# A change to a kernel

A Trainium2 kernel in raw Bass. Each change is traced through the code before it is run; then its result is given, and at the end why.

## The inputs

From the reference program:

~~~python
kernel_name = 'mk_gnn_resnorm_d1_gnn_r8_1e477b'
_drawn_inputs = setup_inputs
def setup_inputs(seed: int=0):
    np.random.seed(seed)
    _w = jnp.asarray
    def _rec_inputs():
        import jax
        import jax.numpy as jnp
        _gk = jax.random.key(seed)
        x = -8.776e-05 + 1 * jax.random.normal(jax.random.fold_in(_gk, 1), (1250, 512), jnp.float32)
        _s = jax.random.randint(jax.random.fold_in(_gk, 2), (10000,), 0, 1250, jnp.int32)
        _d = jax.random.randint(jax.random.fold_in(_gk, 3), (10000,), 0, 1250, jnp.int32)
        _loop = jnp.arange(1250, dtype=jnp.int32)
        src = jnp.concatenate([_s, _d, _loop])
        dst = jnp.concatenate([_d, _s, _loop])
        _o = jnp.argsort(dst, stable=True)
        src = src[_o]
        dst = dst[_o]
        return (x, src, dst)
    x, src, dst = _rec_inputs()
    def _L0_gnn_setup():
        import jax, jax.numpy as jnp
        import numpy as np
        N_NODES = 1250
        IN_F = 512
        OUT_F = 512
        N_EDGES = 20000
        GRID_SIZE = 5
        SPLINE_ORDER = 3
        ALPHA = 0.2
        def _grid():
            step = 2.0 / GRID_SIZE
            return jnp.arange(-SPLINE_ORDER, GRID_SIZE + SPLINE_ORDER + 1, dtype=jnp.float32) * step - 1.0
        def _b_splines(x, grid):
            x = x[..., None]
            bases = ((x >= grid[:-1]) & (x < grid[1:])).astype(x.dtype)
            for p in range(1, SPLINE_ORDER + 1):
                left = (x - grid[:-(p + 1)]) / (grid[p:-1] - grid[:-(p + 1)]) * bases[..., :-1]
                right = (grid[p + 1:] - x) / (grid[p + 1:] - grid[1:-p]) * bases[..., 1:]
                bases = left + right
            return bases
        key = jax.random.key(seed)
        k1, k2, k3, k4, k5, k6 = jax.random.split(key, 6)
        h = jax.random.normal(k1, (N_NODES, IN_F), dtype=jnp.float32)
        edge_index = jax.random.randint(k2, (2, N_EDGES), 0, N_NODES, dtype=jnp.int64)
        xav = float(np.sqrt(2.0 / (IN_F + OUT_F))) * 1.414
        W = jax.random.normal(k3, (IN_F, OUT_F), dtype=jnp.float32) * xav
        a = jax.random.normal(k4, (2 * OUT_F, 1), dtype=jnp.float32) * float(np.sqrt(2.0 / (2 * OUT_F + 1)))
        base_w = jax.random.normal(k5, (OUT_F, IN_F), dtype=jnp.float32) * xav
        n_coef = GRID_SIZE + SPLINE_ORDER
        spline_w = jax.random.normal(k6, (OUT_F, IN_F, n_coef), dtype=jnp.float32) * 0.1
        return {'h': h, 'W': W, 'a': a, 'base_w': base_w, 'spline_w': spline_w, 'edge_index': edge_index}
    _L0_gnn_all = _L0_gnn_setup()
    _L0_gnn_in = {k: v for k, v in _L0_gnn_all.items() if k in ('W', 'a', 'base_w', 'spline_w')}
    del _L0_gnn_all
    return {'x': x, 'src': src, 'dst': dst, 'L0_gnn_W': _L0_gnn_in['W'], 'L0_gnn_a': _L0_gnn_in['a'], 'L0_gnn_base_w': _L0_gnn_in['base_w'], 'L0_gnn_spline_w': _L0_gnn_in['spline_w']}
def setup_inputs(seed=0):
    import zlib
    import numpy as np
    out = dict(_drawn_inputs(seed))
    spreads = {}
    factors = {}
    for name, (base, spread) in spreads.items():
        noise = np.random.default_rng([zlib.crc32(name.encode()), seed]).standard_normal(out[name].shape)
        drawn = base * np.exp(spread * noise) if base else spread * noise
        out[name] = jnp.asarray(drawn.astype(out[name].dtype))
    for name, factor in factors.items():
        out[name] = (out[name] * factor).astype(out[name].dtype)
    return out
~~~

## The kernel

This version passes the check below. Parts that the changes do not touch are left out, as marked.

~~~python
import math
from contextlib import ExitStack
import concourse.bass as bass
from concourse import mybir
N = 1250
F = 512
NC = 168
NBLK = NC // 2
NCP = 176
NT = 10
RP = 1280
LASTP = N - 128 * (NT - 1)
DW = 50
ND = N // DW
CW = DW * NT
LW = 32
LND = RP // LW
MV = LW * NT
TB = 8
NB = NC // TB
# ... lines 21 to 33 stand in the diff
    lo, hi = max(middle(t) - REACH[t // TB], 0), min(middle(t) + REACH[t // TB], ND * CW)
    return [(w, max(lo, CW * w), min(hi, CW * w + CW)) for w in range(lo // CW, (hi - 1) // CW + 1)]
FIRST_TILE = [min(t for t in range(NV) if w in [p[0] for p in stretches(t)]) for w in range(ND)]
LAST_TILE = [max(t for t in range(NV) if w in [p[0] for p in stretches(t)]) for w in range(ND)]
NP = 8
RINGED = (3, 5, 7, 9, 11, 13)
SLOT = 5120
HALF, NEXT, BEGUN = 512, 880, 500
ALU = mybir.AluOpType
ACT = mybir.ActivationFunctionType
AX = mybir.AxisListType
F32 = mybir.dt.float32
F16 = mybir.dt.float16
BF16 = mybir.dt.bfloat16
# ... lines 48 to 59 stand in the diff
        def sb(name, shape, dt=F32):
            return ctx.enter_context(nc.sbuf_tensor(name, shape, dt))
        def sem(name):
            return ctx.enter_context(nc.semaphore(name))
        PS = ctx.enter_context(nc.psum_tensor("PS", [128, 8, 512], F32))
        ident = sb("ident", [128, 128])
        im = sb("im", [128, MV], F16)
# ... lines 67 to 74 stand in the diff
        lplace = sb("lplace", [128, LND, 2])
        r_size = sb("r_size", [1, 5], U16)
        tile_of = sb("tile_of", [128, 2])
        bound = sb("bound", [128, 2, 2])
        bend = sb("bend", [128, 2, 2])
        outside = sb("outside", [128, 3, 2])
# ... lines 81 to 83 left out
        most = sb("most", [8, 1])
        limit = sb("limit", [1, 5, 4])
        turns = sb("turns", [1, 2])
        half = sb("half", [128, 1])
        av = sb("av", [128, 4, 2])
        wa = sb("wa", [128, 4, 2])
        bias = sb("bias", [128, 2 * NP + 2])
        s_part = sb("s_part", [128, NT])
        tmax = sb("tmax", [128, NT])
# ... lines 93 to 95 left out
        den = sb("den", [128, 2, NT])
        den0 = sb("den0", [128, 2])
        st = sb("st", [128, 5, 6])
        mv = sb("mv", [128, 5, 2])
        sd = sb("sd", [128, 5])
        nb = sb("nb", [128, 5])
        eps = sb("eps", [128, 1])
        arena = sb("arena", [128, 39 * SLOT // 4])
        base = nc.sbuf_base - 39 * SLOT
        def at(name, slot, shape, dt=F32, off=0):
            return nc.alloc_sbuf_tensor_at(name, shape, dt, offset=base + slot * SLOT + off)
        xh = at("xh", 0, [128, NT, F], F32R)
        trow = at("trow", 4, [128, RP])
        t_row = nc.dram_tensor("t_row", (2, RP), F32)
# ... lines 110 to 118 stand in the diff
        pl = at("pl", 26, [128, 3, NT, 128], F32R)
        yr = at("yr", 29, [128, 2, F])
        W4 = 4 * F * 2
        R = 23 * SLOT
        scrap = at("scrap", 0, [128, RP], BF16, R + 11 * W4 + 2048)
        ex = at("ex", 33, [128, 3, RP])
        wt = at("wt", 29, [128, 4, F])
        ei = at("ei", 31, [128, 2, NCP], I32)
# ... lines 127 to 133 stand in the diff
        left_key = at("left_key", 36, [128, NCP, 2], F32, 2816)
        NSR, NWS, NWR, NLR = 3, 3, 3, 3
        v_at = (12, 13, 14), (10, 11, 8), (5, 6, 7)
        vset = [[at(f"v{s}{k}", slot, [128, RP]) for k, slot in enumerate(v_at[s])] for s in range(3)]
        s_at = (33, 35), (4, 9), (34, 36)
        sh, sl = ([at(f"s{j}{k}", s_at[k][j], [128, RP], F32R) for k in range(NSR)] for j in range(2))
# ... lines 140 to 144 left out
        wl = [at(f"wl{k}", 0, [128, 2, F], F32R, o) for k, o in enumerate(l_at)]
        xr = at("xr", 17, [128, 5, F])
        s_edge, s_dn, s_w, s_xt, s_xh, s_xr, s_out = (sem(f"s_{n}") for n in (
            "edge", "dn", "w", "xt", "xh", "xr", "out"))
        s_xa = [sem(f"s_xa{i}") for i in range(2)]
        s_wr = [sem(f"s_wr{i}") for i in range(NWR)]
# ... lines 151 to 160 stand in the diff
             "lk", "by_mk", "off", "by", "sq", "neg", "war", "wa", "srow", "trow", "scol", "cnt", "hole", "gentle", "ex", "phi", "ya", "ev", "abs", "q2", "a2",
             "silu", "shi", "root", "fina"))
        (s_rt, s_war_p, s_wa_p, s_sr, s_sc, s_tb, s_ct, s_ovp, s_t, s_agg, s_back, s_unit, s_tile) = (
            sem(f"t_{n}") for n in (
                "rt", "war", "wa", "sr", "sc", "tb", "ct", "ovp", "t", "agg", "back", "unit", "tile"))
        units = [(g, h, q) for g in range(2) for h in range(2) for q in range(NP + 1)]
        NU = len(units)
        HU = NU // 2
        ring = [u for u in range(NU) if u % HU in RINGED]
        kept = [v for v in range(HU) if v not in RINGED]
        spl = [u for u in range(NU) if units[u][2]]
# ... lines 172 to 185 stand in the diff
            return min(TB * b + TB, NV)
        def taken(w):
            return next(k + 1 for k, (v, n) in enumerate(TAKEN) if v <= w < v + n)
        def within(v, lo, hi):
            return nc.s_assert_within(v, lo, hi, skip_runtime_bounds_check_because=CLAMPED)
        def loaded(e, table, lo, hi, least, most):
            _, v = nc.values_load_multi_w_load_instructions(
# ... lines 193 to 235 left out
        def _(e):
# ... lines 237 to 292 left out
        @block.gpsimd
        def _(e):
            e.iota(im[:, :], [[1, MV]], base=-MV // 2, channel_multiplier=0,
                   allow_small_or_imprecise_dtypes=True).then_inc(s_setup, 1)
            e.iota(mid[:, :], [[PER_BATCH, NCP // TB], [PER_TILE, TB]], base=MID, channel_multiplier=0,
# ... lines 298 to 303 stand in the diff
            e.affine_select(out=ident[:, :], in_=ident[:, :], compare_op=ALU.not_equal, fill=1.0, base=0,
                            pattern=[[-1, 128]], channel_multiplier=1).then_inc(s_setup, 1)
            e.memset(xh[:, NT - 1, :].bitcast(F32), 0.0).then_inc(s_setup, 1)
# ... lines 307 to 312 stand in the diff
                   allow_small_or_imprecise_dtypes=True).then_inc(s_setup, 1)
            e.iota(way[:, 1, :], [[1, 2]], base=1, channel_multiplier=2,
                   allow_small_or_imprecise_dtypes=True).then_inc(s_setup, 1)
            for p in range(NP):
                e.memset(bias[:, p:p + 1], 5.5 - (p + 2)).then_inc(s_setup, 1)
            for p in range(NP):
                e.memset(bias[:, NP + p:NP + p + 1], 0.5 ** 0.5 * (5.5 - (p + 2))).then_inc(s_setup, 1)
            e.memset(bias[:, 2 * NP:2 * NP + 1], 2.0 * (1 / 6) ** 0.5).then_inc(s_setup, 1)
            e.iota(lplace[:, :, :], [[MV, LND], [0, 2]], base=MV // 2, channel_multiplier=0,
                   allow_small_or_imprecise_dtypes=True).then_inc(s_setup, 1)
# ... lines 323 to 326 left out
            m.then_inc(s_setup, 1)
            e.wait_ge(s_w, 32)
            e.wait_ge(s_setup, SETUP["rest"])
            e.dma_start(xh[:, 0:NT - 1, :], x[0:1152, :].rearrange("(w p) i -> p w i", p=128)).then_inc(s_xh, 16)
            e.dma_start(xh[0:LASTP, NT - 1, :], x[1152:N, :]).then_inc(s_xh, 16)
            for part, (lo, hi) in enumerate(zip(ADDED, ADDED[1:] + (NT - 1,))):
                e.wait_ge(s_neg, NT if hi == NT - 1 else hi)
                e.dma_start(xl[:, lo:hi, :], x[128 * lo:128 * hi, :].rearrange("(w p) i -> p w i", p=128), accum_op=ALU.add
                            ).then_inc(s_xa[min(part, 1)], 16)
            e.dma_start(xl[0:LASTP, NT - 1, :], x[1152:N, :], accum_op=ALU.add).then_inc(s_xa[1], 16)
            for u in range(NU):
                if u >= NWS:
                    e.wait_ge(*unit_used(u - NWS))
                    e.wait_ge(s_wlo, lows(u - NWS))
                elif u == 0:
                    e.wait_ge(s_agg, 1)
                elif u == 2:
                    e.wait_ge(s_agg, NT)
# ... lines 345 to 368 stand in the diff
            m.then_inc(s_reach, 1)
            e.memset(C[:, :, N:RP], 0).then_inc(s_reach, 1)
            e.memset(top[:, 0:LW], -BIG).then_inc(s_touch, 1)
            t = tile_of[0:NBLK, :]
            e.wait_ge(s_setup, SETUP["tile"])
            e.tensor_scalar(bend[0:NBLK, 0, :], t, -HALFWAY, None, ALU.add).then_inc(s_bound, 1)
            e.tensor_scalar(bound[0:NBLK, 0, :], t, STEP, MID - 0.875, ALU.mult, ALU.add).then_inc(s_bound, 1)
            e.tensor_scalar(bound[0:NBLK, 1, :], t, STEP, MID - 0.875 - NT, ALU.mult, ALU.add).then_inc(s_bound, 1)
            e.wait_ge(s_bound, 1)
            e.scalar_tensor_tensor(out=bend[0:NBLK, 1, :], in0=bend[0:NBLK, 0, :], scalar=(NARROW - WIDE) / HALFWAY ** 2,
                                   in1=bend[0:NBLK, 0, :], op0=ALU.mult, op1=ALU.mult).then_inc(s_bound, 1)
            e.wait_ge(s_bound, 4)
            e.scalar_tensor_tensor(out=bound[0:NBLK, 1, :], in0=bend[0:NBLK, 1, :], scalar=WIDE, in1=bound[0:NBLK, 1, :],
                                   op0=ALU.add, op1=ALU.add).then_inc(s_bound, 1)
            e.tensor_scalar(bend[0:NBLK, 1, :], bend[0:NBLK, 1, :], WIDE, None, ALU.add).then_inc(s_bound, 1)
            e.wait_ge(s_bound, 6)
            e.tensor_tensor(bound[0:NBLK, 0, :], bound[0:NBLK, 0, :], bend[0:NBLK, 1, :], ALU.subtract
                            ).then_inc(s_bound, 1)
            e.wait_ge(s_edge, 16)
            e.tensor_scalar(et[:, 0, :], ei[:, 0, :], 7, None, ALU.arith_shift_right).then_inc(s_bits, 1)
            e.tensor_scalar(et[:, 1, :], ei[:, 0, :], 127, None, ALU.bitwise_and).then_inc(s_bits, 1)
            e.wait_ge(s_bits, 1)
            e.scalar_tensor_tensor(out=left_col[:, :], in0=ei[:, 1, :], scalar=float(NT), in1=et[:, 0, :],
# ... lines 392 to 400 stand in the diff
                e.tensor_reduce(mm[0:NBLK, 1, :], dn[0:NBLK, :, :], AX.X, ALU.max).then_inc(s_tab, 1)
            def left_tiles():
                e.wait_ge(s_tab, 2)
                e.wait_ge(s_bound, 7)
                for v in range(2):
                    e.scalar_tensor_tensor(out=outside[0:NBLK, v, :], in0=mm[0:NBLK, v, :], scalar=float(NT),
                                           in1=bound[0:NBLK, v, :], op0=ALU.mult, op1=(ALU.is_lt, ALU.is_gt)[v]
                                           ).then_inc(s_tab, 1)
                e.tensor_scalar(block_of[0:NBLK, :, :], mm[0:NBLK, :, :], 5, None, ALU.arith_shift_right
                                ).then_inc(s_tab, 1)
            def left_any():
                e.wait_ge(s_tab, 4)
                e.tensor_tensor(outside[0:NBLK, 2, :], outside[0:NBLK, 0, :], outside[0:NBLK, 1, :], ALU.max
                                ).then_inc(s_tab, 1)
            def left_ends():
                f = outside[0:NBLK, 2, :]
                e.wait_ge(s_tab, 6)
                e.wait_ge(s_setup, SETUP["up"])
                e.tensor_tensor(ends[0:NBLK, 0:2, :], way[0:NBLK, :, :], f.unsqueeze(1).broadcast_to([NBLK, 2, 2]),
                                ALU.mult).then_inc(s_tab, 1)
                e.scalar_tensor_tensor(out=ends[0:NBLK, 2, :], in0=block_of[0:NBLK, 0, :], scalar=float(LND), in1=f,
                                       op0=ALU.subtract, op1=ALU.mult, reverse0=True).then_inc(s_tab, 1)
                e.scalar_tensor_tensor(out=ends[0:NBLK, 3, :], in0=block_of[0:NBLK, 1, :], scalar=1.0, in1=f,
                                       op0=ALU.add, op1=ALU.mult).then_inc(s_tab, 1)
            def most_of_tiles():
                e.wait_ge(s_rt, 1)
                e.tensor_reduce(most[:, :], PS[0:8, 7, 128:128 + NBLK], AX.X, ALU.max).then_inc(s_tab, 1)
            def most_of_halves():
                e.wait_ge(s_rt, 2)
                e.tensor_reduce(limit[:, 0, :], PS[0:1, 7, 256:264].rearrange("p (k j) -> p k j", j=2), AX.X, ALU.max
                                ).then_inc(s_tab, 1)
            def left_none():
                e.wait_ge(s_tab, 11)
                e.wait_ge(s_setup, SETUP["limits"])
                e.tensor_tensor(limit[:, 4, :], limit[:, 0, :], limit[:, 1, :], ALU.mult).then_inc(s_tab, 1)
                e.tensor_scalar(turns[:, 0:1], limit[:, 0, 0:1], 0.0, None, ALU.is_equal).then_inc(s_tab, 1)
            def left_limits():
                e.wait_ge(s_tab, 12)
                e.tensor_tensor(limit[:, 4, :], limit[:, 4, :], limit[:, 2, :], ALU.add).then_inc(s_tab, 1)
                e.wait_ge(s_tab, 14)
                e.scalar_tensor_tensor(out=limit[:, 4, :], in0=limit[:, 3, :], scalar=turns[:, 0:1], in1=limit[:, 4, :],
                                       op0=ALU.mult, op1=ALU.add).then_inc(s_tab, 1)
            first_tile, first_block, after_block = (limit[:, 4, k:k + 1] for k in (0, 2, 3))
            def left_numbers():
                e.wait_ge(s_tab, 15)
                ends_of = limit[:, 4, :].rearrange("p (k j) -> p k j", j=2)
                sizes = r_size[:, 0:4].rearrange("p (k j) -> p k j", j=2)
                e.tensor_copy(sizes[:, :, 0], ends_of[:, :, 0]).then_inc(s_tab, 1)
                e.tensor_tensor(sizes[:, :, 1], ends_of[:, :, 1], ends_of[:, :, 0], ALU.subtract).then_inc(s_tab, 1)
                e.tensor_tensor(turns[:, 1:2], after_block, first_block, ALU.subtract).then_inc(s_tab, 1)
            def left_table():
                e.wait_ge(s_tab, 18)
                e.scalar_tensor_tensor(out=r_size[:, 4:5], in0=limit[:, 4, 1:2], scalar=first_tile, in1=turns[:, 1:2],
                                       op0=ALU.subtract, op1=ALU.mult).then_inc(s_tab, 1)
            def left_inside():
                e.wait_ge(s_sq, 1)
                e.wait_ge(s_reach, 2)
                e.tensor_tensor(left_in[:, :], left_sq[:, :], reach_col[:, :], ALU.is_lt).then_inc(s_left, 1)
            def left_keys():
                e.wait_ge(s_left, 1)
# ... lines 461 to 496 stand in the diff
                            (0, NC), (1, NC + 1), (0, LND - 1), (1, LND), (1, LND * NC))))
            def greatest_of(j, d, k):
                return e.tensor_tensor_reduce(out=scrap[:, d], in0=trow[:, d], in1=Z[:, j, d], scale=1.0,
                                              scalar=-BIG, op0=ALU.subtract, op1=ALU.max, accum_out=top[:, k:k + 1])
            def marks(w0, w1, j0=0, j1=NT):
# ... lines 502 to 511 left out
            e.wait_ge(s_left, 2)
            with e.Fori(0, tiles) as j:
# ... lines 514 to 517 left out
                with e.Fori(within(n0, 0, LND * NC), within(n1, 1, LND * NC)) as n:
                    w = within(n + start, 0, LND - 1)
                    d = bass.ds(w * LW, LW)
                    e.tensor_tensor(kk[:, :, :], left_key[:, bass.ds(tile, 1), :], lplace[:, bass.ds(w, 1), :],
                                    ALU.subtract).then_inc(s_ovk, 1)
# ... lines 523 to 570 left out
            def small(j):
# ... lines 572 to 584 left out
            def weigh(j, p=0):
                lo, hi = pieces(j)[p]
# ... lines 587 to 692 left out
            def scale(w):
# ... lines 694 to 718 left out
            for u in range(4, NU + 1):
# ... lines 720 to 731 left out
                if 5 < w <= 10:
                    scale(w - 6)
            for w in range(5, NT):
                residual(w)
                moments(w)
                scale(w)
        @block.scalar
# ... lines 739 to 774 stand in the diff
                e.mul(strow[0:98, 1, :], PS[0:98, 6, 0:384], SLOPE).then_inc(s_srow, 1)
            def evacuate_counts(w, n):
                ps = PS[:, w % 6:w % 6 + n, 0:CW].rearrange("p w (b a) -> p a w b", a=NT)
                c, z = (t[:, :, DW * w:DW * (w + n)].rearrange("p a (w b) -> p a w b", w=n) for t in (C, Z))
                e.wait_ge(s_ct, LAST_TILE[w + n - 1] + 1)
                e.copy(c, ps).then_inc(s_cnt, 1)
                if w >= MARKED:
                    return
                if w == 0:
                    e.wait_ge(s_setup, SETUP["bigb"])
                e.activation(z, ps, ACT.Relu, bias=bias[:, 2 * NP + 1:2 * NP + 2], scale=-BIG).then_inc(s_hole, 1)
            def minus_x(k):
# ... lines 787 to 817 stand in the diff
                              PS[:, 6 + k % 2, lo // 64:hi // 64].rearrange("p (j a) -> p j a", a=2)[:, :, 0], SLOPE - 1
                              ).then_inc(s_scol, 1)
            for k in range(len(NEGATIVE_AT), NT):
                minus_x(k)
            def grow(j, p=0):
                lo, hi = pieces(j)[p]
                b = ex[:, j % 3, lo:hi]
                if (j, p) != (0, 0):
                    e.wait_ge(s_z, upto(j, p) - 1)
                e.wait_ge(s_small, smalls(j + 1))
                e.activation(b, b, ACT.Exp, bias=sm[:, 1, j:j + 1]).then_inc(s_ex, 1)
# ... lines 829 to 835 left out
            def normalise(j):
                e.wait_ge(s_agg, j + 1)
                e.wait_ge(s_rden, j + 1)
                if j >= 2:
                    e.wait_ge(s_back, j - 1)
                e.mul(yr[:, j % 2, :], PS[:, 5 + j % 2, :], den[:, 1, j:j + 1]).then_inc(s_ya, 1)
            def evacuate(j):
                e.wait_ge(s_back, j + 1)
                e.copy(xt[:, :, 128 * j:128 * j + 128], PS[:, 7, :].rearrange("p (f r) -> p f r", f=4)).then_inc(s_ev, 1)
# ... lines 845 to 881 left out
            def scale(w):
# ... lines 883 to 932 left out
        def _(e):
# ... lines 934 to 942 left out
            def w_times_a(c):
                if c == 0:
                    e.wait_ge(s_w, 32)
                    e.matmul(PS[:, 6, 0:128], nought[:, 0:128], nought[:, 0:128], start=True, stop=True)
                for k in range(4):
                    m = e.matmul(PS[32 * k:32 * k + 2, 6, 0:128], av[:, c, :], wt[:, c, 128 * k:128 * k + 128],
                                 start=(c == 0), stop=(c == 3))
                if c == 3:
                    m.then_inc(s_war_p, 1)
# ... lines 952 to 960 left out
            def st_rows(it):
                if it == 0:
                    e.wait_ge(s_wa, 1)
                    e.wait_ge(s_xt, 16)
                    e.wait_ge(s_setup, SETUP["xpad"])
                    e.matmul(PS[:, 6, 0:384], nought[:, 0:128], nought[:, 0:384], start=True, stop=True)
                for k, (lo, hi) in enumerate(TCH):
                    m = e.matmul(PS[32 * k:32 * k + 2, 6, 0:hi - lo], wa[:, it, :], xt0[:, it, lo:hi], start=(it == 0),
                                 stop=(it == 3))
                if it == 3:
                    m.then_inc(s_sr, 1)
            def s_column():
                e.wait_ge(s_srow, 2)
                e.wait_ge(s_tab, 11)
# ... lines 975 to 981 left out
                    m.then_inc(s_sc, 1)
            def cleared(w):
                e.matmul(PS[:, w % 6, 0:CW], nought[:, 0:128], nought[:, 0:CW], start=True, stop=False)
            def keep_warm(n):
                for k in range(n):
                    e.matmul(PS[:, 6, 0:CW], nought[:, 0:128], nought[:, 0:CW], start=True, stop=True)
# ... lines 988 to 1023 stand in the diff
                    left = loaded(e, r_size, 4, 5, 1, LND * NC)[0]
            e.wait_ge(s_scol, 4)
            with e.Fori(0, left) as n:
                e.wait_ge(s_ovm, n + 1)
                e.nop(nofuse=True)
                e.matmul(PS[:, 7, 0:MV], one_still[:, 0, :], one_moving[:, 0, :], start=True, stop=True
                         ).then_inc(s_ovp, 1)
            def turn(j, p=0):
                a, b = blocks(j, p)
                e.wait_ge(s_p, upto(j, p))
                if b == NT:
                    e.wait_ge(s_setup, SETUP["wpad"])
                if j >= 2:
                    e.wait_ge(s_plo, upto(j - 2, len(pieces(j - 2)) - 1))
                for k in range(a, b):
                    if j and k == 8:
                        e.wait_ge(s_plo, upto(j - 1, len(pieces(j - 1)) - 1))
# ... lines 1041 to 1094 left out
            def product(u, ic, tl):
# ... lines 1096 to 1098 left out
                first = h == 0 and q == 0 and ic == 0
# ... lines 1100 to 1106 left out
                hi, lo = whole_parts(sh, u), whole_parts(sl, u)
# ... lines 1108 to 1162 left out
~~~

## The check

Each version is built for the chip and then run in the instruction-level simulator with its race detector on. The run must end, and the outputs must be finite and agree with the reference within bounds. A version can fail by a data race, a semaphore race, a deadlock, NaN or inf, wrong values, a read of memory that it has not written, or a refusal by the build. The simulator fills memory that was never written with NaN and refuses most reads of bytes that still belong to an earlier tile.

## Change 1, to the kernel above

~~~diff
--- before.py
+++ after.py
@@ -21,13 +21,31 @@
 NV = NC - 1
 NOWHERE = 1255
 RB = 4
-BY_SCALAR, BY_TOO = 3, 12
+BY_SCALAR = 5
+SINGLE = (0, BY_SCALAR, NB - 3, NB - 2, NB - 1)
+LANES = 8
 MID, PER_TILE, PER_BATCH = 45, 75, 602
 WIDE, NARROW = 158.0, 90.0
 STEP, HALFWAY = 75.25, (NC - 1) / 2
 def reach(t):
     return WIDE - (WIDE - NARROW) * ((t - HALFWAY) / HALFWAY) ** 2
-REACH = [2 * math.ceil(max(reach(t) + 1 for t in range(TB * b, TB * b + TB)) / 2) for b in range(NB)]
+def groups():
+    found, b = [], 0
+    while b < NB:
+        n = 1 if b in SINGLE or b + 1 in SINGLE else 2
+        found.append((b, n))
+        b += n
+    return found
+GROUPS = groups()
+IN_LANES = [b not in (0, BY_SCALAR) for b, _ in GROUPS]
+NG = len(GROUPS)
+GROUP_OF = [g for g, (_, n) in enumerate(GROUPS) for _ in range(n)]
+def reach_of(g):
+    b, n = GROUPS[g]
+    most = max(reach(t) + 1 for t in range(TB * b, TB * (b + n)))
+    step = LANES if IN_LANES[g] else 2
+    return step * math.ceil(most / step)
+REACH = [reach_of(g) for g in GROUP_OF]
 def middle(t):
     return MID + PER_BATCH * (t // TB) + PER_TILE * (t % TB)
 def stretches(t):
@@ -48,12 +66,13 @@
 F32R = mybir.dt.float32r
 I32 = mybir.dt.int32
 U16 = mybir.dt.uint16
+F8 = mybir.dt.float8e4
 BIG = 1.0e30
 SLOPE = 0.2
 EPS = 1e-5
 CLAMPED = "the table of ranges is clamped on the chip before it is loaded"
 SETUP = {n: k + 1 for k, n in enumerate(
-    ["im", "mid", "tile", "nought", "id0", "ident", "rest", "xpad", "bigb", "wpad", "half", "eps", "down", "up"]
+    ["im", "mid", "tile", "im8", "lane", "nought", "id0", "ident", "rest", "xpad", "bigb", "wpad", "half", "eps", "down", "up"]
     + [f"bias{p}" for p in range(2 * NP + 1)] + ["lplace", "limits"])}
 def build(nc, x, xT, edges, dstN, WT, a2, baseT, splT, out):
     with ExitStack() as ctx:
@@ -67,8 +86,10 @@
         one_still = sb("one_still", [128, 1, 128], BF16)
         one_moving = sb("one_moving", [128, 1, MV], BF16)
         mk = sb("mk", [128, NCP, 2], F16)
-        mk_by = sb("mk_by", [128, 2, TB])
+        mk_by = sb("mk_by", [128, TB])
         off = sb("off", [128, TB // 2, 2 * REACH[BY_SCALAR]], F16)
+        im8 = sb("im8", [128, MV // LANES], F16)
+        lane = sb("lane", [128, LANES], F16)
         lk = sb("lk", [128, NCP, 2], F16)
         kk = sb("kk", [128, 1, 2], F16)
         mm = sb("mm", [128, 2, 2], I32)
@@ -110,9 +131,10 @@
         C = at("C", 5, [128, NT, RP], U16)
         Z = at("Z", 10, [128, NT, RP], BF16)
         xt0 = at("xt0", 19, [128, 4, RP])
-        oh = at("oh", 23, [128, RB, TB, MV], BF16)
-        still = at("still", 27, [128, RB, TB, 128], BF16)
-        nought = at("nought", 28, [128, HALF], BF16, 3072)
+        oh = [at(f"oh{k}", 23 + k, [128, TB, MV], BF16) for k in range(RB)]
+        oh8 = [at(f"oh8{k}", 23 + k, [128, 2 * TB, MV], F8) for k in range(RB)]
+        still = [at(f"still{k}", slot, [128, 2 * TB, 128], BF16) for k, slot in enumerate((27, 28, 37, 38))]
+        nought = at("nought", 28, [128, HALF], BF16, 4096)
         xl = at("xl", 15, [128, NT, F], F32R)
         xt = at("xt", 19, [128, 4, RP])
         ph = at("ph", 23, [128, 3, NT, 128], F32R)
@@ -127,7 +149,13 @@
         et = at("et", 31, [128, 2, NCP], I32, 1408)
         mid = at("mid", 31, [128, NCP], F32, 2816)
         dn = at("dn", 33, [128, 2, 128], I32)
-        off_too = [at(f"off{k}", 34 + k, [128, TB // 2, 2 * REACH[BY_TOO]], F16) for k in range(2)]
+        hit = [at(f"hit{k}", 34 + k, [128, 2 * TB, MV // LANES], F16) for k in range(2)]
+        pat8 = at("pat8", 34, [128, NCP, LANES], F8, 1280)
+        gk = at("gk", 35, [128, NCP, 2], F16, 1280)
+        mi = at("mi", 31, [128, NCP], I32, 3520)
+        ln = at("ln", 31, [128, NCP], I32, 4224)
+        gi = at("gi", 34, [128, NCP], I32, 2688)
+        lp = at("lp", 35, [128, NCP, 2], F16, 1984)
         war = at("war", 33, [128, 128], F32, 2048)
         strow = at("strow", 32, [128, 2, 384])
         left_col, left_sq, left_in, reach_col = (at(f"left{k}", 36, [128, NCP], F32, 704 * k) for k in range(4))
@@ -151,10 +179,12 @@
         s_wh = [sem(f"s_wh{i}") for i in range(NWS)]
         s_tline = sem("s_tline")
         s_setup = sem("s_setup")
-        (s_reach, s_bits, s_col, s_mk, s_bound, s_left, s_tab, s_mv, s_head, s_ovk, s_ovm, s_ovs, s_ova, s_ovz, s_marked, s_early, s_near, s_touch, s_first, s_next, s_begun, s_late, s_tmax, s_small, s_z, s_p, s_den, s_rden, s_plo,
+        s_gk = sem("s_gk")
+        s_pat = sem("s_pat")
+        (s_reach, s_bits, s_col, s_mk, s_bound, s_left, s_tab, s_mi, s_ln, s_hit, s_mv, s_head, s_ovk, s_ovm, s_ovs, s_ova, s_ovz, s_marked, s_early, s_near, s_touch, s_first, s_next, s_begun, s_late, s_tmax, s_small, s_z, s_p, s_den, s_rden, s_plo,
          s_a3, s_b3, s_spl, s_slo, s_wlo, s_res, s_bns, s_bna, s_rstd, s_nb, s_fin) = (
             sem(f"v_{n}") for n in (
-                "reach", "bits", "col", "mk", "bound", "left", "tab", "mv", "head", "ovk", "ovm", "ovs", "ova", "ovz", "marked", "early", "near", "touch", "first", "next", "begun", "late", "tmax", "small", "z", "p", "den", "rden", "plo",
+                "reach", "bits", "col", "mk", "bound", "left", "tab", "mi", "ln", "hit", "mv", "head", "ovk", "ovm", "ovs", "ova", "ovz", "marked", "early", "near", "touch", "first", "next", "begun", "late", "tmax", "small", "z", "p", "den", "rden", "plo",
                 "a3", "b3", "spl", "slo", "wlo", "res", "bns", "bna", "rstd", "nb", "fin"))
         (s_lk, s_by_mk, s_off, s_by, s_sq, s_neg, s_war, s_wa, s_srow, s_trow, s_scol, s_cnt, s_hole, s_gentle, s_ex, s_phi, s_ya, s_ev, s_abs, s_q2, s_a2,
          s_silu, s_shi, s_root, s_fina) = (sem(f"a_{n}") for n in (
@@ -172,14 +202,11 @@
         sq6, sq2 = (1 / 6) ** 0.5, 0.5 ** 0.5
         GR = (5 * 128, N - 5 * 128)
         TCH = ((0, 384), (384, 768), (768, 1024), (1024, RP))
-        WA_AT, WT_AT, ST_AT, SC_AT = (0, 1, 2, 3), 5, (7, 8, 9, 10), 12
-        ENDS_AT, MOST_AT, SIZES_AT = 6, 8, NB - 1
-        NEGATIVE_AT = {8 + k: k for k in range(NT - 3)}
-        DIFFERENCES_AT, ONES_AT = (4, 5, 6, 7), (8, 9)
+        LOADS_AT = NB - 3
+        NEGATIVE_AT = {10 + k: k for k in range(NT - 1)}
         ADDED = (0, 4, NT - 3)
         TAKEN = [(w, 2) for w in range(0, 22, 2)] + [(22, 1), (23, 1), (24, 1)]
         MARKED, NEAR = 20, 2
-        LOADS_AT = SIZES_AT - 2
         WARM_AT = range(11, NB - 2)
         TABLE = 19
         def done(b):
@@ -298,6 +325,10 @@
                    allow_small_or_imprecise_dtypes=True).then_inc(s_setup, 1)
             e.iota(tile_of[:, :], [[1, 2]], base=0, channel_multiplier=2,
                    allow_small_or_imprecise_dtypes=True).then_inc(s_setup, 1)
+            e.iota(im8[:, :], [[LANES, MV // LANES]], base=-MV // 2, channel_multiplier=0,
+                   allow_small_or_imprecise_dtypes=True).then_inc(s_setup, 1)
+            e.iota(lane[:, :], [[1, LANES]], base=0, channel_multiplier=0,
+                   allow_small_or_imprecise_dtypes=True).then_inc(s_setup, 1)
             e.memset(nought[:, :], 0.0).then_inc(s_setup, 1)
             e.memset(ident[:, :], 0.0).then_inc(s_setup, 1)
             e.wait_ge(s_setup, SETUP["id0"])
@@ -307,6 +338,10 @@
             e.memset(xt0[:, :, N:RP], 0.0).then_inc(s_setup, 1)
             e.memset(bias[:, 2 * NP + 1:2 * NP + 2], BIG).then_inc(s_setup, 1)
             e.memset(ex[:, 0:3, N:RP], 0.0).then_inc(s_setup, 1)
+            e.wait_ge(s_ln, 1)
+            e.tensor_copy(gk[:, :, :], gi[:, :].unsqueeze(2).broadcast_to([128, NCP, 2])).then_inc(s_gk, 1)
+            e.wait_ge(s_ln, 2)
+            e.tensor_copy(lp[:, :, :], ln[:, :].unsqueeze(2).broadcast_to([128, NCP, 2])).then_inc(s_gk, 1)
             e.memset(half[:, :], 0.5).then_inc(s_setup, 1)
             e.memset(eps[:, :], EPS).then_inc(s_setup, 1)
             e.iota(way[:, 0, :], [[-1, 2]], base=NC, channel_multiplier=-2,
@@ -345,24 +380,54 @@
                 e.dma_start(wh[u % NWS][:, :, :], w_source(u)).then_inc(s_wh[u % NWS], 16)
         @block.vector
         def _(e):
-            def moving(b):
-                if b >= RB:
-                    e.wait_ge(s_ct, done(b - RB))
-                if b in (BY_SCALAR, BY_TOO):
-                    return
-                h = REACH[b]
+            def moving():
+                h = REACH[0]
+                e.wait_ge(s_mk, 1)
                 e.tensor_tensor(
-                    oh[:, b % RB, :, 0:2 * h].rearrange("p k (m b) -> p k m b", b=2),
+                    oh[0][:, :, 0:2 * h].rearrange("p k (m b) -> p k m b", b=2),
                     im[:, MV // 2 - h:MV // 2 + h].rearrange("p (m b) -> p m b", b=2).unsqueeze(1)
                     .broadcast_to([128, TB, h, 2]),
-                    mk[:, TB * b:TB * b + TB, :].unsqueeze(2).broadcast_to([128, TB, h, 2]),
-                    ALU.is_equal).then_inc(s_mv, 1)
+                    mk[:, 0:TB, :].unsqueeze(2).broadcast_to([128, TB, h, 2]), ALU.is_equal).then_inc(s_mv, 1)
+            def hits(g):
+                b, n = GROUPS[g]
+                k, m = TB * n, REACH[b] // LANES
+                if g == 1:
+                    e.wait_ge(s_gk, 1)
+                    e.wait_ge(s_setup, SETUP["im8"])
+                e.tensor_tensor(
+                    hit[g % 2][:, 0:k, 0:2 * m].rearrange("p k (m b) -> p k m b", b=2),
+                    im8[:, MV // 2 // LANES - m:MV // 2 // LANES + m].rearrange("p (m b) -> p m b", b=2).unsqueeze(1)
+                    .broadcast_to([128, k, m, 2]),
+                    gk[:, TB * b:TB * b + k, :].unsqueeze(2).broadcast_to([128, k, m, 2]), ALU.is_equal).then_inc(s_hit, 1)
+            def lane_table():
+                e.wait_ge(s_gk, 2)
+                e.wait_ge(s_setup, SETUP["lane"])
+                e.tensor_tensor(pat8[:, :, :].rearrange("p k (m b) -> p k m b", b=2),
+                                lane[:, :].rearrange("p (m b) -> p m b", b=2).unsqueeze(1)
+                                .broadcast_to([128, NCP, LANES // 2, 2]),
+                                lp[:, :, :].unsqueeze(2).broadcast_to([128, NCP, LANES // 2, 2]), ALU.is_equal,
+                                saturate=False
+                                ).then_inc(s_pat, 1)
+            def lanes(g):
+                b, n = GROUPS[g]
+                k, m, q = TB * n, 2 * REACH[b] // LANES, LANES // 4
+                if g == 1:
+                    e.wait_ge(s_pat, 1)
+                e.wait_ge(s_hit, sum(IN_LANES[0:g + 1]))
+                e.tensor_tensor(
+                    oh8[g % RB][:, 0:k, 0:LANES * m].bitcast(I32).rearrange("p k (m b) -> p k m b", b=q),
+                    hit[g % 2][:, 0:k, 0:m].unsqueeze(3).broadcast_to([128, k, m, q]),
+                    pat8[:, TB * b:TB * b + k, :].bitcast(I32).unsqueeze(2).broadcast_to([128, k, m, q]), ALU.mult).then_inc(s_mv, 1)
             def places_of(k):
                 return im[:, MV // 2:MV // 2 + 128].rearrange("p (m b) -> p m b", b=2).unsqueeze(1).broadcast_to(
                     [128, k, 64, 2])
-            def one_hot_still(b):
-                e.tensor_tensor(still[:, b % RB, :, :].rearrange("p k (m b) -> p k m b", b=2), places_of(TB),
-                                lk[:, TB * b:TB * b + TB, :].unsqueeze(2).broadcast_to([128, TB, 64, 2]), ALU.is_equal
+            def one_hot_still(g):
+                b, n = GROUPS[g]
+                k = TB * n
+                if g >= RB:
+                    e.wait_ge(s_ct, done(sum(GROUPS[g - RB]) - 1))
+                e.tensor_tensor(still[g % RB][:, 0:k, :].rearrange("p k (m b) -> p k m b", b=2), places_of(k),
+                                lk[:, TB * b:TB * b + k, :].unsqueeze(2).broadcast_to([128, k, 64, 2]), ALU.is_equal
                                 ).then_inc(s_head, 1)
             for b in range(NCP // TB):
                 m = e.memset(reach_col[:, TB * b:TB * b + TB], float(REACH[b] ** 2) if b < NB else 0.0)
@@ -392,9 +457,10 @@
                                    op0=ALU.mult, op1=ALU.add).then_inc(s_col, 1)
             e.wait_ge(s_setup, SETUP["mid"])
             e.wait_ge(s_col, 1)
-            e.tensor_tensor(mk[:, :, :], left_col[:, :].unsqueeze(2).broadcast_to([128, NCP, 2]),
-                            mid[:, :].unsqueeze(2).broadcast_to([128, NCP, 2]), ALU.subtract).then_inc(s_mk, 1)
-            e.wait_ge(s_mk, 1)
+            e.tensor_tensor(mi[:, :], left_col[:, :], mid[:, :], ALU.subtract).then_inc(s_mi, 1)
+            e.wait_ge(s_mi, 1)
+            e.tensor_scalar(gi[:, :], mi[:, :], -LANES, None, ALU.bitwise_and).then_inc(s_ln, 1)
+            e.tensor_scalar(ln[:, :], mi[:, :], LANES - 1, None, ALU.bitwise_and).then_inc(s_ln, 1)
             def least_and_most():
                 e.wait_ge(s_dn, 16)
                 e.tensor_reduce(mm[0:NBLK, 0, :], dn[0:NBLK, :, :], AX.X, ALU.min).then_inc(s_tab, 1)
@@ -461,36 +527,43 @@
                 e.scalar_tensor_tensor(out=left_key[:, :, :], in0=left_in[:, :].unsqueeze(2).broadcast_to([128, NCP, 2]),
                                        scalar=30000.0, in1=left_col[:, :].unsqueeze(2).broadcast_to([128, NCP, 2]),
                                        op0=ALU.mult, op1=ALU.add).then_inc(s_left, 1)
-            for b in range(NB):
-                moving(b)
-                if b == 0:
-                    e.wait_ge(s_lk, 1)
-                one_hot_still(b)
-                if b == 1:
+            e.wait_ge(s_lk, 1)
+            e.wait_ge(s_setup, SETUP["im"])
+            one_hot_still(0)
+            moving()
+            for g in range(1, NG):
+                if IN_LANES[g]:
+                    hits(g)
+                if g == 3:
+                    left_any()
+                if g == 4:
+                    left_inside()
+                if g == 6:
+                    most_of_tiles()
+                if g == 8:
+                    most_of_halves()
+                if g == 9:
+                    left_numbers()
+                if g == 1:
+                    lane_table()
+                one_hot_still(g)
+                if g == 2:
+                    left_tiles()
+                if g == 3:
+                    left_ends()
+                if g == 4:
+                    left_keys()
+                if g == 8:
+                    left_none()
+                if g == 9:
+                    left_table()
+                if IN_LANES[g]:
+                    lanes(g)
+                if g == 1:
                     least_and_most()
-                if b == 2:
-                    left_tiles()
-                if b == 3:
-                    left_any()
-                if b == 4:
-                    left_ends()
-                if b == 6:
-                    left_inside()
-                if b == 7:
-                    left_keys()
-                if b == ENDS_AT + 2:
-                    most_of_tiles()
-                if b == MOST_AT + 4:
-                    most_of_halves()
-                if b == MOST_AT + 5:
-                    left_none()
-                if b == MOST_AT + 6:
+                if g == 8:
                     left_limits()
-                if b == MOST_AT + 7:
-                    left_numbers()
-                if b == MOST_AT + 8:
-                    left_table()
-                if b == LOADS_AT:
+                if GROUPS[g][0] == LOADS_AT:
                     e.wait_ge(s_tab, TABLE)
                     first, tiles, first_win, many, left = (
                         within(v, *ends) for v, ends in zip(loaded(e, r_size, 0, 5, 0, LND * NC), (
@@ -739,36 +812,26 @@
         def _(e):
             e.wait_ge(s_bits, 2)
             e.copy(lk[:, :, :], et[:, 1, :].unsqueeze(2).broadcast_to([128, NCP, 2])).then_inc(s_lk, 1)
+            e.wait_ge(s_mi, 1)
+            e.copy(mk[:, :, :], mi[:, :].unsqueeze(2).broadcast_to([128, NCP, 2])).then_inc(s_mk, 1)
             def moving_by_scalar():
                 h, b = REACH[BY_SCALAR], BY_SCALAR
                 k = TB // 2
                 e.wait_ge(s_setup, SETUP["im"])
                 e.wait_ge(s_mk, 1)
-                apart = TB * (BY_TOO - b)
-                e.copy(mk_by[:, :, :], mk[:, TB * b:TB * b + 2 * apart, 0].rearrange("p (a k) -> p a k", a=2)[:, :, 0:TB]
-                       ).then_inc(s_by_mk, 1)
+                e.copy(mk_by[:, :], mk[:, TB * b:TB * b + TB, 0]).then_inc(s_by_mk, 1)
                 e.wait_ge(s_by_mk, 1)
                 for part in range(2):
                     if part:
                         e.wait_ge(s_by, part)
                     for t in range(k):
                         m = e.activation(off[:, t, :], im[:, MV // 2 - h:MV // 2 + h], ACT.Abs,
-                                         bias=mk_by[:, 0, part * k + t:part * k + t + 1], scale=-1.0)
+                                         bias=mk_by[:, part * k + t:part * k + t + 1], scale=-1.0)
                     m.then_inc(s_off, 1)
                     e.wait_ge(s_off, part + 1)
-                    e.activation(oh[:, b % RB, part * k:part * k + k, 0:2 * h], off[:, :, :], ACT.Relu, bias=1.0,
+                    e.activation(oh[GROUP_OF[b] % RB][:, part * k:part * k + k, 0:2 * h], off[:, :, :], ACT.Relu, bias=1.0,
                                  scale=-1.0).then_inc(s_by, 1)
             moving_by_scalar()
-            def differences(t):
-                h = REACH[BY_TOO]
-                return e.activation(off_too[t // 4][:, t % 4, :], im[:, MV // 2 - h:MV // 2 + h], ACT.Abs,
-                                    bias=mk_by[:, 1, t:t + 1], scale=-1.0).then_inc(s_off, 1)
-            def ones_of(part):
-                h, k = REACH[BY_TOO], TB // 2
-                e.wait_ge(s_ct, done(BY_TOO - RB))
-                e.wait_ge(s_off, 2 + k * part + k)
-                e.activation(oh[:, BY_TOO % RB, part * k:part * k + k, 0:2 * h], off_too[part][:, :, :], ACT.Relu, bias=1.0,
-                             scale=-1.0).then_inc(s_by, 1)
             def st_rows():
                 e.wait_ge(s_sr, 1)
                 e.copy(strow[0:98, 0, :], PS[0:98, 6, 0:384]).then_inc(s_srow, 1)
@@ -787,31 +850,25 @@
                 e.wait_ge(s_xh, 32)
                 e.mul(xl[:, k, :], xh[:, k, :].bitcast(F32), -1.0).then_inc(s_neg, 1)
             for b in range(NB):
+                if b == 3:
+                    e.wait_ge(s_war_p, 1)
+                    e.copy(war[0:98, :], PS[0:98, 6, 0:128]).then_inc(s_war, 1)
+                if b == 5:
+                    e.wait_ge(s_wa_p, 4)
+                    e.copy(wa[:, :, :].rearrange("p (a b) c -> p a b c", b=2),
+                           PS[:, 6:8, 0:4].rearrange("p b (a c) -> p a b c", c=2)).then_inc(s_wa, 1)
+                if b == 10:
+                    st_rows()
                 for w, n in TAKEN:
                     if LAST_TILE[w + n - 1] // TB == b:
                         evacuate_counts(w, n)
-                if b == WA_AT[-1]:
-                    e.wait_ge(s_war_p, 1)
-                    e.copy(war[0:98, :], PS[0:98, 6, 0:128]).then_inc(s_war, 1)
-                if b == WT_AT:
-                    e.wait_ge(s_wa_p, 4)
-                    e.copy(wa[:, :, :].rearrange("p (a b) c -> p a b c", b=2),
-                           PS[:, 6:8, 0:4].rearrange("p b (a c) -> p a b c", c=2)).then_inc(s_wa, 1)
                 if b == 2:
                     e.wait_ge(s_setup, SETUP["half"])
-                    e.wait_ge(s_mk, 1)
                     e.activation(left_sq[:, :], mk[:, :, 0], ACT.Square, bias=half[:, :]).then_inc(s_sq, 1)
-                if b in DIFFERENCES_AT:
-                    differences(2 * DIFFERENCES_AT.index(b))
-                    differences(2 * DIFFERENCES_AT.index(b) + 1)
-                if b in ONES_AT:
-                    ones_of(ONES_AT.index(b))
-                if b == ST_AT[-1]:
-                    st_rows()
                 if b in NEGATIVE_AT:
                     k = NEGATIVE_AT[b]
                     minus_x(k)
-                if b == SC_AT:
+                if b == 15:
                     e.wait_ge(s_sc, 4)
                     for k, (lo, hi) in enumerate(TCH):
                         e.mul(s_part[:, lo // 128:hi // 128],
@@ -988,36 +1045,37 @@
             e.wait_ge(s_setup, SETUP["nought"])
             for w in range(6):
                 cleared(w)
-            for b in range(NB):
+            for g, (b, n) in enumerate(GROUPS):
                 if b == BY_SCALAR:
                     e.wait_ge(s_by, 2)
-                elif b == BY_TOO:
-                    e.wait_ge(s_by, 4)
                 else:
-                    e.wait_ge(s_mv, b + 1 - (b > BY_SCALAR) - (b > BY_TOO))
-                e.wait_ge(s_head, b + 1)
-                for t in range(TB * b, done(b)):
-                    o = middle(t) - REACH[b]
+                    e.wait_ge(s_mv, g + 1 - (b > BY_SCALAR))
+                e.wait_ge(s_head, g + 1)
+                moved = (oh8 if IN_LANES[g] else oh)[g % RB]
+                for t in range(TB * b, done(b + n - 1)):
+                    k, o = t - TB * b, middle(t) - REACH[b]
                     for w, lo, hi in stretches(t):
                         if w >= 6 and t == FIRST_TILE[w]:
                             e.wait_ge(s_hole, taken(w - 6))
                             cleared(w)
-                        m = e.matmul(PS[:, w % 6, lo - CW * w:hi - CW * w], still[:, b % RB, t % TB, :],
-                                     oh[:, b % RB, t % TB, lo - o:hi - o], start=False, stop=(t == LAST_TILE[w]))
+                        m = e.matmul(PS[:, w % 6, lo - CW * w:hi - CW * w], still[g % RB][:, k, :],
+                                     moved[:, k, lo - o:hi - o], start=False, stop=(t == LAST_TILE[w]))
                     m.then_inc(s_ct, 1)
                 if b in WARM_AT:
                     e.matmul(PS[:, w % 6, 0:CW], nought[:, 0:128], nought[:, 0:CW], start=False, stop=False)
-                if b in WA_AT:
-                    w_times_a(WA_AT.index(b))
-                if b == WT_AT:
+                if g in (1, 2):
+                    w_times_a(2 * g - 2)
+                    w_times_a(2 * g - 1)
+                if g == 3:
                     wa_column()
-                if b == ENDS_AT:
+                if g == 4:
                     ends_along()
-                if b == MOST_AT:
+                if g in (4, 5):
+                    st_rows(2 * g - 8)
+                    st_rows(2 * g - 7)
+                if g == 6:
                     most_along()
-                if b in ST_AT:
-                    st_rows(ST_AT.index(b))
-                if b == SC_AT:
+                if g == 8:
                     s_column()
                 if b == LOADS_AT:
                     e.wait_ge(s_tab, TABLE)
~~~

### Trace

1. Hunks in order.
- Constants: `BY_SCALAR = 5`, `GROUPS`, `IN_LANES`, `REACH` per group, multiple of 8 for lane groups.
- `F8`; `SETUP` gains `im8`, `lane`.
- `mk_by` shrinks; new `im8`, `lane`.
- `oh`, `oh8` on slots 23-26; `still` on 27, 28, 37, 38; `nought` moves to offset 4096 of slot 28.
- `off_too` goes; new `hit`, `pat8`, `gk`, `gi`, `lp` (slots 34, 35), `mi`, `ln` (slot 31).
- New semaphores `s_gk`, `s_pat`, `s_mi`, `s_ln`, `s_hit`.
- Schedule constants; `NEGATIVE_AT` has 9 entries.
- GpSimd: two iotas, two copies into `gk`, `lp`.
- Vector: `moving`, `hits`, `lane_table`, `lanes`, `one_hot_still`; `mi`, `gi`, `ln`; group loop.
- Scalar: writes `mk`; `differences`, `ones_of` removed; PSUM copies moved.
- Tensor: group loop, side work moved.

2. Groups. NB = 21, SINGLE = (0, 5, 18, 19, 20). g0 (0,1), g1 (1,2), g2 (3,1), g3 (4,1), g4 (5,1), g5 (6,2), g6 (8,2), g7 (10,2), g8 (12,2), g9 (14,2), g10 (16,2)? b+1 = 17 is not single, so (16,2); g11 (18,1), g12, g13. Correction for g2: b = 3, b+1 = 4 is not single, so g2 = (3,2). Then g3 (5,1), g4 (6,2), g5 (8,2), g6 (10,2), g7 (12,2), g8 (14,2), g9 (16,2), g10 (18,1), g11 (19,1), g12 (20,1). NG = 13; `IN_LANES` false at g0 and g3. Largest reach+1 is about 159, giving REACH 160, 2h = 320 = MV.

3. Space. `oh8` 16×320 = 5120 bytes, one slot, same as `oh`. `still` 16×128×2 = 4096; `nought` 4096..5120 of slot 28. `hit` 16×40×2 = 1280. Slot 34: `pat8` 1280..2688, `gi` 2688..3392. Slot 35: `gk` 1280..1984, `lp` 1984..2688. Slot 31: `mid` 2816..3520, `mi` ..4224, `ln` ..4928. Slots 37, 38 lie within 39; `left_key` ends at 4224 of slot 36. All disjoint.

4. Counts. `s_mv`: g0 gives 1, g1 2, g2 3, g4 4. Tensor waits `g + 1 - (b > BY_SCALAR)`: g2 3, g4 4, g12 12. Match. `s_hit` wait `sum(IN_LANES[0:g + 1])`: g1 1, g4 3. Match. `s_head` is g+1. The `SETUP` order matches the inserted iotas; the `s_gk` copies do not touch `s_setup`.

5. Can `lanes(g)` overwrite `oh8[g % RB]` under a matmul? `one_hot_still(g)` waits `s_ct >= done(sum(GROUPS[g - RB]) - 1)` earlier on the vector queue: g4 waits 8, g5 waits done(2) = 24, g7 waits done(5) = 48, which also follows the scalar write of `oh[3]`. Group 3 is the first user of slot 26, so the scalar write needs no wait. Those waits close the cross-engine side.

6. Can `hits(g)` overwrite `hit[g % 2]` before an earlier `lanes` has read it? `hits(4)` follows `lanes(2)`, with `one_hot_still(3)` and small ops between; `hits(6)` follows `lanes(4)`. For g6, the waits passed before it include `s_hit >= 4` at `lanes(5)`, an increment by `hits(5)`, issued after `lanes(4)`. For g4, `left_ends` waits `s_tab >= 6`, the increment of `left_any`, issued after `lanes(2)`. The Trainium skill page "PSUM — Partial Sum Buffer" gives the VectorE queue as strict FIFO, so a later completion covers the earlier read. `hits(5)` against `lanes(1)`: covered by `s_hit >= 2` at `lanes(2)`.

7. `s_tab` order: least_and_most 1-2 (g1), left_tiles 3-5 (g2), left_any 6, left_ends 7-9 (g3), most_of_tiles 10 (g6), most_of_halves 11, left_none 12-13, left_limits 14-15 (g8), left_numbers 16-18, left_table 19 (g9) = TABLE. Same sequence as before.

8. Cycle through side work? Tensor `ends_along` runs after g4's matmuls, vector waits `s_rt >= 1` at g6 before `one_hot_still(6)`; g4 needs only `lanes(4)`. `most_along` after g6 needs `s_tab` 10, given at g6. `s_column` after g8 waits `s_tab >= 11`, given at the start of g8. The bodies of `ends_along`, `most_along`, `wa_column` are left out.

9. Tensor against scalar. `middle(t)` ≈ 45 + 75.25t; window w≥6 waits `s_hole >= taken(w - 6)`. Scalar b=3 waits `s_war_p`, given after tile 39. Window 6 (column 3000, reach near 144) opens near tile 37 and needs pair (0,1), whose last tile is near 14, evacuated at b=1. Scalar b=5 waits `s_wa_p` after tile 47; window 8 opens near tile 50. Scalar b=10 waits `s_sr` after g5 (tile 79); window 12 opens near tile 77 and needs pair (6,7), last tile near 54, b=6. Scalar b=15 waits `s_sc` after g8 (tile 127); window 19 opens near 124, needs (12,13), last tile near 94, b=11. Window 20 opens near 131. No cycle.

10. Banks 6 and 7. The scalar `wa` copy reads `PS[:, 6:8, 0:4]` at b=5; tensor `ends_along` at g4 writes bank 7 and comes before `st_rows(0)` with its `e.wait_ge(s_wa, 1)`. Before the change it also followed `wa_column` and preceded `st_rows`; its waits are left out. `most_along` writes bank 7 while scalar reads bank 6. `s_column` waits `s_srow >= 2` and `s_tab >= 11`, after both readers.

11. `mk`. Scalar writes it and waits `s_mk >= 1` in `moving_by_scalar`, which covers the dropped wait before `left_sq`. Vector `moving` waits `s_mk`. GpSimd waits `s_ln` 1 and 2, which depend only on `s_edge` and `SETUP["mid"]`, both earlier.

12. Values. `gi = mi & -8`, `ln = mi & 7` hold for negatives. `im8` = -160 + 8j; slice 20-m..20+m with m = h/8 starts at -h. Column 8j+l is offset -h+8j+l, matching `o = middle(t) - REACH[b]`. Large `gi` rounded to F16 stays outside ±160.

13. Does `lanes` carry `pat8` bits exactly? `pat8` holds fp8 1.0 = 0x38 in one byte of eight, so each int32 word is 0 or 0x38 shifted by 0, 8, 16, 24; the largest is 0x38000000, below 2^31. The Trainium skill page "VectorE: DVE Perf Modes" warns that integers pass through fp32 and are exact only below 2^24; these words have three significant bits, so fp32 holds them exactly, and the factor is 0 or 1. Shapes [128, k, m, 2] agree: 8m bytes are 2m words.

14. Legality. The matmul now pairs BF16 `still` with F8 `moved`; `lanes` mixes F16 and I32 inputs into I32; `lane_table` writes F8 with `saturate=False`. On mixed matmul dtypes the Trainium skill does not say. This stays open. Slice starts are byte offsets, legal for a 1-byte dtype.

15. `minus_x` runs k = 0..8 at b = 10..18, then 9 after the loop: `s_neg` reaches 10 in order, fitting `ADDED`.

16. Weighing. No certain fault appears in the printed lines. Open risks, ranked: refusal of the mixed-dtype matmul or I32 product, then a bank race in the left-out helpers. The riskiest new access is `lanes(g)` overwriting `oh8[g % RB]`, closed by `e.wait_ge(s_ct, done(sum(GROUPS[g - RB]) - 1))`. The version is expected to pass.

Verdict before the run: it passes the check (chance of passing: 66 in 100).

### Result

The version passed the check. It also gave the right result on a Trainium2 chip.

## Why change 1 passed

A near version read memory that it had not written, or went out of bounds:

~~~text
RuntimeError: Attempt to read data for sbuf tensor pat_86 (id: 84) accessed memory that's potentially conflicting with
  - pat8_85 (line 127, 
~~~

From that version to this one:

~~~diff
--- before.py
+++ after.py
@@ -134,5 +134,4 @@
         oh = [at(f"oh{k}", 23 + k, [128, TB, MV], BF16) for k in range(RB)]
         oh8 = [at(f"oh8{k}", 23 + k, [128, 2 * TB, MV], F8) for k in range(RB)]
-        word = [at(f"word{k}", 23 + k, [128, 2 * TB, MV // 4], I32) for k in range(RB)]
         still = [at(f"still{k}", slot, [128, 2 * TB, 128], BF16) for k, slot in enumerate((27, 28, 37, 38))]
         nought = at("nought", 28, [128, HALF], BF16, 4096)
@@ -153,5 +152,4 @@
         hit = [at(f"hit{k}", 34 + k, [128, 2 * TB, MV // LANES], F16) for k in range(2)]
         pat8 = at("pat8", 34, [128, NCP, LANES], F8, 1280)
-        pat = at("pat", 34, [128, NCP, LANES // 4], I32, 1280)
         gk = at("gk", 35, [128, NCP, 2], F16, 1280)
         mi = at("mi", 31, [128, NCP], I32, 3520)
@@ -418,7 +416,7 @@
                 e.wait_ge(s_hit, sum(IN_LANES[0:g + 1]))
                 e.tensor_tensor(
-                    word[g % RB][:, 0:k, 0:q * m].rearrange("p k (m b) -> p k m b", b=q),
+                    oh8[g % RB][:, 0:k, 0:LANES * m].bitcast(I32).rearrange("p k (m b) -> p k m b", b=q),
                     hit[g % 2][:, 0:k, 0:m].unsqueeze(3).broadcast_to([128, k, m, q]),
-                    pat[:, TB * b:TB * b + k, :].unsqueeze(2).broadcast_to([128, k, m, q]), ALU.mult).then_inc(s_mv, 1)
+                    pat8[:, TB * b:TB * b + k, :].bitcast(I32).unsqueeze(2).broadcast_to([128, k, m, q]), ALU.mult).then_inc(s_mv, 1)
             def places_of(k):
                 return im[:, MV // 2:MV // 2 + 128].rearrange("p (m b) -> p m b", b=2).unsqueeze(1).broadcast_to(
~~~

The tightest place is `lanes`, where fp8 bytes are handled as 32-bit words. `lane_table` writes `pat8` as F8, `lanes` reads those bytes as I32 and writes I32 words, and the matmul reads them again as F8 through `moved`. The passing version keeps writer and reader of these bytes under one tensor name and changes only the view: `pat8[:, TB * b:TB * b + k, :].bitcast(I32)` and `oh8[g % RB][:, 0:k, 0:LANES * m].bitcast(I32)`.

The near version declared a second tensor, `pat`, at slot 34, offset 1280, over the same 1408 bytes as `pat8`. Nothing in the printed lines writes under the name `pat`, so its read was refused: the message names `pat_86` as conflicting with `pat8_85`. The rule comes from the check and the message: most reads of bytes must go under the name of the tensor that last wrote them. `s_pat` ordered that read in both versions, so the refusal concerns ownership, not timing; on a chip the bytes would likely have been the same (not run). `word`, written over `oh8` and then read by the matmul as `oh8`, would likely have met the same refusal (not run).

Reuse of `oh8[g % RB]` is ordered by `e.wait_ge(s_ct, done(sum(GROUPS[g - RB]) - 1))` in `one_hot_still`.

The trace in hindsight. Steps 5 and 13 carried the forecast: the `s_ct` wait, and words of three significant bits that fp32 holds exactly. No step noted that the `bitcast` views keep writer and reader under one name.

Step 6 stands: `sum(IN_LANES[0:6])` is 4, given by `hits(5)`, which is issued after `lanes(4)`, and `hits(2)` is issued after `lanes(1)`. Step 2's first list of groups, from "g2 (3,1)" on, is false; the step corrects it itself, and the corrected list of 13 groups is right. Step 11's "depend only on" omits the vector's wait for `SETUP["tile"]`, which GpSimd also gives earlier, so its conclusion holds.

Steps 8 and 10 rested on left-out helpers. The simulator and chip runs settle step 14's doubt on the BF16 by F8 matmul and the I32 product.

To carry over. When a change reads or writes the same SBUF bytes at another dtype, check that every read uses the tensor name that wrote them, as a `bitcast` view does; most reads through a second tensor placed at the same offset, which did not write those bytes, are refused by the simulator even when a semaphore orders the accesses.
